# A change to a kernel

A Trainium2 kernel in raw Bass. Each change is traced through the code before it is run; then its result is given, and at the end why.

## The inputs

From the reference program:

~~~python
kernel_name = 'mk_adj_preln_d1_adj_r2_10f0ae'
_drawn_inputs = setup_inputs
def setup_inputs(seed: int=0):
    np.random.seed(seed)
    _w = jnp.asarray
    def _rec_inputs():
        import jax
        import jax.numpy as jnp
        _gk = jax.random.key(seed)
        x = -0.0001538 + 1 * jax.random.normal(jax.random.fold_in(_gk, 1), (128, 128, 384), jnp.float32)
        _w = (1.0 + jnp.arange(128, dtype=jnp.float32)) ** (-0.5)
        _w = _w / _w.mean()
        _pij = jnp.clip(0.125 * _w[:, None] * _w[None, :], 0.0, 1.0)
        _a = jax.random.uniform(jax.random.fold_in(_gk, 2), (128, 128, 128)) < _pij
        _a = jnp.logical_or(_a, jnp.swapaxes(_a, -1, -2))
        _a = jnp.logical_or(_a, jnp.eye(128, dtype=bool))
        _af = _a.astype(jnp.float32)
        _af = _af * jax.random.uniform(jax.random.fold_in(_gk, 3), (128, 128, 128), jnp.float32, 0.05, 4.42607)
        adj = _af
        return (x, adj)
    x, adj = _rec_inputs()
    def _L0_gnn_setup():
        import jax, jax.numpy as jnp
        import numpy as np
        NUM_HEADS = 12
        HIDDEN = 384
        HEAD = HIDDEN // NUM_HEADS
        SCALE = HIDDEN ** (-0.5)
        key = jax.random.key(seed)
        ks = jax.random.split(key, 8)
        B, N = (16, 256)
        std = HIDDEN ** (-0.5)
        return {'x': jax.random.normal(ks[0], (B, N, HIDDEN), dtype=jnp.float32), 'encoding_bias': jax.random.normal(ks[1], (B, N, N), dtype=jnp.float32), 'Wq': jax.random.normal(ks[2], (HIDDEN, HIDDEN), dtype=jnp.float32) * std, 'Wk': jax.random.normal(ks[3], (HIDDEN, HIDDEN), dtype=jnp.float32) * std, 'Wv': jax.random.normal(ks[4], (HIDDEN, HIDDEN), dtype=jnp.float32) * std, 'bv': jax.random.normal(ks[5], (HIDDEN,), dtype=jnp.float32) * 0.01, 'Wo': jax.random.normal(ks[6], (HIDDEN, HIDDEN), dtype=jnp.float32) * std, 'bo': jax.random.normal(ks[7], (HIDDEN,), dtype=jnp.float32) * 0.01}
    _L0_gnn_all = _L0_gnn_setup()
    _L0_gnn_in = {k: v for k, v in _L0_gnn_all.items() if k in ('Wq', 'Wk', 'Wv', 'bv', 'Wo', 'bo')}
    del _L0_gnn_all
    return {'x': x, 'adj': adj, 'L0_gnn_Wq': _L0_gnn_in['Wq'], 'L0_gnn_Wk': _L0_gnn_in['Wk'], 'L0_gnn_Wv': _L0_gnn_in['Wv'], 'L0_gnn_bv': _L0_gnn_in['bv'], 'L0_gnn_Wo': _L0_gnn_in['Wo'], 'L0_gnn_bo': _L0_gnn_in['bo']}
def setup_inputs(seed=0):
    import zlib
    import numpy as np
    out = dict(_drawn_inputs(seed))
    spreads = {}
    factors = {'L0_gnn_Wq': 3.928, 'L0_gnn_Wk': 3.898, 'L0_gnn_bv': 5.599, 'L0_gnn_bo': 6.18}
    for name, (base, spread) in spreads.items():
        noise = np.random.default_rng([zlib.crc32(name.encode()), seed]).standard_normal(out[name].shape)
        drawn = base * np.exp(spread * noise) if base else spread * noise
        out[name] = jnp.asarray(drawn.astype(out[name].dtype))
    for name, factor in factors.items():
        out[name] = (out[name] * factor).astype(out[name].dtype)
    return out
~~~

## The kernel

This version passes the check below. Parts that the changes do not touch are left out, as marked.

~~~python
from contextlib import ExitStack
import concourse.bass as bass
from concourse import mybir
F32 = mybir.dt.float32
F32R = mybir.dt.float32r
ALU = mybir.AluOpType
ACT = mybir.ActivationFunctionType
AX_X = mybir.AxisListType.X
HEADS = 12
PAIR = 2
RING = 4
X_RING = 12
V_RING = 8
ASIDE_RING = 3
EPS = 1e-5
DMA = 16
SQUARE = 32
BANKS = 4
EVEN_USES = ["h_t0", "h_t1", "qk0", "o", "qk1", "qk2", "v"]
ODD_USES = ["av0", "av1", "qk0", "o", "qk1", "qk2", "v"]
USES = [(0, name) for name in EVEN_USES] + [(1, name) for name in ODD_USES]
AHEAD = {"av0": -5, "av1": -4, "h_t0": 4, "h_t1": 5, "o": -5, "v": 2}
BY_PE = 3
LAST_TILES = (0, 2, 1)
TURN, SCORE = "turn", "score"
TILE_BANKS = {3: ((TURN, 2), (TURN, 0), (TURN, 0)), 2: ((SCORE, 0), (SCORE, 1), (SCORE, 2)),
              1: ((SCORE, 0), (SCORE, 1), (SCORE, 2))}
AV_BANKS = {6: (TURN, 3), 5: (TURN, 1), 4: (SCORE, 3), 3: (TURN, 3), 2: (TURN, 1)}
LAST_AV_BANKS = ((TURN, 3), (TURN, 2), (SCORE, 0))
O_BANKS = {7: (TURN, 0), 6: (TURN, 2), 5: (TURN, 1), 4: (TURN, 2), 3: (TURN, 0), 2: (SCORE, 3), 1: (TURN, 0)}
EXP_ORDER = [t * 4 + j for half in (0, 2) for t in range(3) for j in (half, half + 1)]
def turn(step, name):
    return step // 2 * len(USES) + USES.index((step % 2, name))
def first_of(step):
    return step - step % PAIR
def attention_layer(nc, x, adj, wq_t, wk_t, wv_t, wo_t, bv, bo, out):
    graphs, nodes, width = x.shape
    head = width // HEADS
    tiles = width // 128
    quads = 128 // head
    scale = float(width) ** -0.5
    squares = nodes // SQUARE
    qk_tiles = 2 * tiles
    halves = 2
    def there(graph):
        return 0 <= graph < graphs
    def landed(graph, ring):
        return DMA * (graph // ring + 1)
    def wait(eng, semaphore, value):
        if value > 0:
            eng.wait_ge(semaphore, value)
    with ExitStack() as ctx:
        def sb(name, shape, dtype=F32):
            return ctx.enter_context(nc.sbuf_tensor(name, [128, *shape], dtype))
        def sem(name):
            return ctx.enter_context(nc.semaphore(name))
        identity = sb("identity", [128])
# ... lines 58 to 66 left out
        x_in = sb("x_in", [X_RING, width])
# ... lines 68 to 72 left out
        var_eps = sb("var_eps", [RING, 1])
        minus_mean = sb("minus_mean", [RING, 1])
        rstd = sb("rstd", [RING, 1])
        h_rows = sb("h_rows", [2, width])
        h_hi = sb("h_hi", [2, tiles, PAIR, nodes], F32R)
        h_lo = sb("h_lo", [2, tiles, PAIR, nodes], F32R)
        qk_t = sb("qk_t", [2, qk_tiles, PAIR, nodes])
        v_rows = sb("v_rows", [V_RING, width])
        scores = sb("scores", [2, tiles, quads, nodes])
# ... lines 82 to 90 left out
        o_lo = sb("o_lo", [2, tiles, nodes], F32R)
        aside = [nc.dram_tensor(f"aside{n}", [128, HEADS * nodes], F32, kind="Internal").ap()
                 for n in range(ASIDE_RING)]
        ps_scores = [ctx.enter_context(nc.psum_tensor(f"ps_scores{j}", [128, 512], F32))
                     for j in range(quads)]
        ps_turn = [ctx.enter_context(nc.psum_tensor(f"ps_turn{n}", [128, 512], F32))
                   for n in range(BANKS)]
# ... lines 98 to 102 left out
        s_stored = [sem(f"s_stored{s}") for s in range(RING)]
        s_aside = [sem(f"s_aside{s}") for s in range(ASIDE_RING)]
        s_moved = [sem(f"s_moved{s}") for s in range(2)]
        s_fetched_last = sem("s_fetched_last")
        s_blank = sem("s_blank")
        s_constants = sem("s_constants")
        s_small = sem("s_small")
        s_h = sem("s_h")
        s_x_bo = sem("s_x_bo")
        s_attn = sem("s_attn")
        s_h_t = sem("s_h_t")
        s_qk = sem("s_qk")
        s_v = sem("s_v")
        s_scores = sem("s_scores")
        s_av = sem("s_av")
        s_o = sem("s_o")
        s_w_hi = sem("s_w_hi")
        s_h_hi = sem("s_h_hi")
# ... lines 121 to 127 left out
        s_h_lo = sem("s_h_lo")
# ... lines 129 to 141 left out
        def rows(dram, graph):
            return dram[bass.ds(graph, 1), :, :].rearrange("g n d -> n (g d)")
        def in_bank(step, name):
            return ps_turn[turn(step, name) % BANKS]
        def last_bank(kind_and_number):
            kind, number = kind_and_number
            return ps_turn[number] if kind == TURN else ps_scores[number]
        def o_bank(graph):
            if graphs - graph in O_BANKS:
                return last_bank(O_BANKS[graphs - graph])
            return in_bank(graph + 5, "o")
        def squares_of(bank):
            return bank[:].rearrange("p (h i a) -> p i h a", h=quads, i=squares)
        def attn_tile(graph, t):
            return attn_t[:, graph % 2, :, t * quads:(t + 1) * quads, :]
        def weight_parts(n, c):
            return w_names.index(n) * tiles + c + 1 if n in "qk" else qk_tiles + w_names.index(n) - 1
        def channels(n, c):
            return slice(c * 128, (c + 1) * 128) if n in "qk" else slice(0, width)
        def h_bank(graph):
            if graph < 4:
                return ps_scores[graph]
            return in_bank(first_of(graph) - 4, f"h_t{graph % 2}")
        def av_bank(graph):
            if graphs - graph in AV_BANKS:
                return last_bank(AV_BANKS[graphs - graph])
            return in_bank(first_of(graph) + 5, f"av{graph % 2}")
        def by_tile(bank):
            return bank[:, 0:width].rearrange("p (t n) -> p t n", t=tiles)
        @block.sync
        def _(sp):
            def load_x(graph):
                wait(sp, s_x_bo, graph - X_RING + 1)
                place = graph % X_RING
                sp.dma_start(x_in[:, place, :], rows(x, graph)).then_inc(s_x[place], DMA)
            def load_adj(graph):
                wait(sp, s_biased, quads * (graph - RING + 1))
                place = graph % RING
                sp.dma_start(adj_in[:, place, :], rows(adj, graph)).then_inc(s_adj[place], DMA)
            def store(graph):
                place = graph % RING
                sp.wait_ge(s_out, graph + 1)
                sp.dma_start(rows(out, graph), out_rows[:, place, :]).then_inc(s_stored[place], DMA)
            def put_aside(graph):
                place = graph % ASIDE_RING
                sp.wait_ge(s_turned, graph + 1)
                if there(graph - ASIDE_RING):
                    sp.wait_ge(s_moved[(graph - ASIDE_RING) % 2], landed(graph - ASIDE_RING, 2))
                places = aside[place].rearrange("(j a) (i f) -> i a j f", j=squares, i=squares)
                for i in range(squares):
                    sp.dma_start(places[i], turned[i * SQUARE:(i + 1) * SQUARE, graph % 2, :, :, :].rearrange(
                        "a j h n -> a j (h n)")).then_inc(s_aside[place], DMA)
            def step(s):
                if there(s + 3):
                    load_adj(s + 3)
                if there(s - 5):
                    store(s - 5)
                if there(s + 10):
                    load_x(s + 10)
                if there(s - 1):
                    put_aside(s - 1)
            def fetch_last(graph):
                place = graph % ASIDE_RING
                sp.wait_ge(s_aside[place], squares * landed(graph, ASIDE_RING))
                sp.wait_ge(s_av, graph - 1)
                sp.dma_start(attn_t[:, graph % 2, :, :, :].rearrange("p i h n -> p (i h n)"),
                             aside[place]).then_inc(s_fetched_last, DMA)
            def load_weights(n, w):
                sp.dma_start(w_full[n][:], w.rearrange("(t p) n -> p t n", p=128)).then_inc(s_weights[n], DMA)
            load_x(0)
            load_x(1)
# ... lines 213 to 216 left out
            load_weights("v", wv_t)
            sp.dma_start(bv_rows[:], bv.partition_broadcast(128)).then_inc(s_bv, DMA)
            load_x(4)
            load_adj(0)
            load_x(5)
            load_adj(1)
            sp.dma_start(bo_rows[:], bo.partition_broadcast(128)).then_inc(s_bo, DMA)
            load_weights("o", wo_t)
            load_adj(2)
            for graph in range(6, 10):
                load_x(graph)
            for s in range(graphs - 2):
                step(s)
# ... lines 230 to 232 left out
            for place in range(RING):
                sp.wait_ge(s_stored[place], DMA * (graphs // RING))
        @block.gpsimd
        def _(pool):
            def scale_of_h(graph):
                place = graph % RING
                pool.wait_ge(s_stats, graph + 1)
                nc.gpsimd.tensor_tensor(var_eps[:, place, :], mean_var[:, place, 1:2], eps_column[:],
                                        ALU.add).then_inc(s_small, 1)
                nc.gpsimd.tensor_tensor(minus_mean[:, place, :], mean_var[:, place, 0:1], minus_one[:],
                                        ALU.mult).then_inc(s_small, 1)
            def root_of_h(graph):
                place = graph % RING
                pool.wait_ge(s_small, 3 * graph + 2)
                nc.gpsimd.tensor_tensor(rstd[:, place, :], var_eps[:, place, :], minus_half[:],
                                        ALU.pow).then_inc(s_small, 1)
            def make_h(graph):
                pool.wait_ge(s_small, 3 * graph + 3)
                wait(pool, s_h_t, graph - 1)
                nc.gpsimd.tensor_scalar(h_rows[:, graph % 2, :], x_in[:, graph % X_RING, :],
                                        minus_mean[:, graph % RING, :], rstd[:, graph % RING, :],
                                        ALU.add, ALU.mult).then_inc(s_h, 1)
            def add_bo(graph):
                if graph == 0:
                    pool.wait_ge(s_bo, DMA)
                wait(pool, s_out, graph - RING + 1)
                nc.gpsimd.tensor_tensor(x_bo[:, graph % RING, :], x_in[:, graph % X_RING, :], bo_rows[:],
                                        ALU.add).then_inc(s_x_bo, 1)
            def normalise(graph):
                pool.wait_ge(s_factor, graph + 1)
                b = graph % 2
                for t in range(tiles):
                    of = slice(t * quads, (t + 1) * quads)
                    nc.gpsimd.tensor_tensor(
                        probs[:, b, of, :], probs[:, b, of, :],
                        factor[:, b, of].unsqueeze(2).to_broadcast([128, quads, nodes]),
                        ALU.mult).then_inc(s_attn, 1)
            def normalise_last(graph, t):
                pool.wait_ge(s_factor, graph + 1)
                of = slice(t * quads, (t + 1) * quads)
                nc.gpsimd.tensor_tensor(
                    probs[:, graph % 2, of, :], probs[:, graph % 2, of, :],
                    factor[:, graph % 2, of].unsqueeze(2).to_broadcast([128, quads, nodes]),
                    ALU.mult).then_inc(s_attn, 1)
            def bias_v(graph):
                if graph == 0:
                    pool.wait_ge(s_bv, DMA)
                pool.wait_ge(s_v_raw, graph + 1)
                nc.gpsimd.tensor_tensor(v_rows[:, graph % V_RING, :], v_rows[:, graph % V_RING, :],
                                        bv_rows[:], ALU.add).then_inc(s_v_out, 1)
            def step(s):
                if there(s - 1):
                    normalise(s - 1)
                if there(s + 7):
                    scale_of_h(s + 7)
                if there(s + 6):
                    make_h(s + 6)
                if there(s + 7):
                    root_of_h(s + 7)
                if there(s - 2):
                    add_bo(s - 2)
                if there(s + 1):
                    bias_v(s + 1)
            nc.gpsimd.memset(identity[:], 0.0).then_inc(s_blank, 1)
            nc.gpsimd.memset(minus_half[:], -0.5).then_inc(s_constants, 1)
            nc.gpsimd.memset(minus_one[:], -1.0).then_inc(s_constants, 1)
            nc.gpsimd.memset(eps_column[:], EPS).then_inc(s_constants, 1)
            pool.wait_ge(s_blank, 1)
            nc.gpsimd.affine_select(out=identity[:], in_=identity[:], compare_op=ALU.not_equal,
                                    fill=1.0, base=0, pattern=[[-1, 128]],
                                    channel_multiplier=1).then_inc(s_constants, 1)
            pool.wait_ge(s_constants, 4)
            for graph in range(4):
                scale_of_h(graph)
                root_of_h(graph)
                make_h(graph)
            scale_of_h(4)
            root_of_h(4)
            make_h(4)
            scale_of_h(5)
            root_of_h(5)
            for s in range(-1, graphs - 2):
                step(s)
            normalise(graphs - 3)
# ... lines 317 to 323 left out
        @block.tensor
        def _(pe):
            def made(step, name):
                if name in AHEAD:
                    return there(step + AHEAD[name]) and not (step < 0 and name in ("h_t0", "h_t1"))
                return there(first_of(step) + PAIR)
            def bank(s, name):
                before = turn(s, name) - BANKS
                while before >= turn(-4, EVEN_USES[0]):
                    odd, n = USES[before % len(USES)]
                    step = before // len(USES) * 2 + odd
                    if made(step, n):
                        if n in ("av0", "av1"):
                            pe.wait_ge(s_o_lo, step + AHEAD[n] + 1)
                        elif n == "o":
                            pe.wait_ge(s_out, step + AHEAD[n] + 1)
                        elif n in ("h_t0", "h_t1"):
                            pe.wait_ge(s_h_lo, step + AHEAD[n] + 1)
                        elif n == "v":
                            pe.wait_ge(s_v_raw, step + AHEAD[n] + 1)
                        else:
                            pe.wait_ge(s_qk_out, tiles * (step + PAIR) + int(n[-1]) + 1)
                        break
                    before -= BANKS
                return in_bank(s, name)
            def split_product(ps, left, right):
                parts = [(0, 0), (0, 1), (1, 0)]
                for t in range(tiles):
                    for n, (a, b) in enumerate(parts):
                        last = nc.tensor.matmul(ps, left(a, t), right(b, t), start=(t == 0 and n == 0),
                                                stop=(t == tiles - 1 and n == len(parts) - 1))
                return last
            def wait_for_weight(graph, n, c):
                if graph == 0:
                    pe.wait_ge(s_w_lo, weight_parts(n, c))
            def transpose_h(graph):
                ps = h_bank(graph)
                if graph >= 4:
                    bank(first_of(graph) - 4, f"h_t{graph % 2}")
                pe.wait_ge(s_h, graph + 1)
                for t in range(tiles):
                    last = nc.tensor.transpose(ps[:, t * nodes:(t + 1) * nodes],
                                               h_rows[:, graph % 2, t * 128:(t + 1) * 128], identity[:])
                last.then_inc(s_h_t, 1)
            def project_qk(s, n):
                first = first_of(s) + PAIR
                tile = s % PAIR * tiles + n
                buffer = first // PAIR % 2
                ps = bank(s, f"qk{n}")
                pe.wait_ge(s_h_lo, first + PAIR)
                name, c = w_names[tile // tiles], tile % tiles
                wait_for_weight(first, name, c)
                split_product(ps[:, 0:PAIR * nodes],
                              lambda a, t: (w_hi, w_lo)[a][name][:, t, c * 128:(c + 1) * 128],
                              lambda b, t: (h_hi, h_lo)[b][:, buffer, t, :, :]).then_inc(s_qk, 1)
            def project_v(s):
                graph = s + AHEAD["v"]
                buffer = graph // PAIR % 2
                ps = bank(s, "v")
                pe.wait_ge(s_h_lo, graph + 1)
                wait_for_weight(graph, "v", 0)
                split_product(ps[:, 0:width],
                              lambda a, t: (h_hi, h_lo)[a][:, buffer, t, graph % PAIR, :],
                              lambda b, t: (w_hi, w_lo)[b]["v"][:, t, :]).then_inc(s_v, 1)
            def make_scores(graph):
                buffer = graph // PAIR % 2
                pe.wait_ge(s_qk_out, tiles * (first_of(graph) + PAIR))
                if graph == 0:
                    pe.wait_ge(s_h_lo, 4)
                for t in range(tiles):
                    for j in range(quads):
                        if t == 0:
                            wait(pe, s_biased, quads * (graph - 1) + j + 1)
                        of = slice(j * head, (j + 1) * head)
                        last = nc.tensor.matmul(ps_scores[j][:, t * nodes:(t + 1) * nodes],
                                                qk_t[of, buffer, t, graph % PAIR, :],
                                                qk_t[of, buffer, tiles + t, graph % PAIR, :],
                                                start=True, stop=True)
                        if t == tiles - 1:
                            last.then_inc(s_scores, 1)
            def attend_tile(graph, ps, t):
                for j in range(quads):
                    c = (t * quads + j) * head
# ... lines 407 to 416 left out
            def attend(s, name):
                graph = s + AHEAD[name]
                ps = bank(s, name)
                pe.wait_ge(s_moved[graph % 2], landed(graph, 2))
                attend_to(graph, ps)
# ... lines 422 to 427 left out
            def project_out(s):
                product_out(s + AHEAD["o"], bank(s, "o"))
# ... lines 430 to 435 left out
            def finish():
# ... lines 437 to 485 left out
                pe.wait_ge(s_last_dve, 2)
                attend_tile(g - 1, last_bank(LAST_AV_BANKS[2]), LAST_TILES[2]).then_inc(s_av, 1)
                pe.wait_ge(s_out, g - 2)
                ps = o_bank(g - 1)
# ... lines 490 to 496 left out
            def step(s):
                pair_ahead = there(first_of(s) + PAIR)
                if s % 2 and there(s - 5):
                    attend(s, "av0")
                    attend(s, "av1")
                if there(s):
                    make_scores(s)
                if s % 2 == 0 and there(s + 4):
                    transpose_h(s + 4)
                    transpose_h(s + 5)
                if pair_ahead:
                    project_qk(s, 0)
                if there(s - 5):
                    project_out(s)
                if pair_ahead:
                    project_qk(s, 1)
                    project_qk(s, 2)
                if there(s + 2):
                    project_v(s)
# ... lines 516 to 532 left out
        def _(act):
            def round_weight(n, c):
                if c == 0:
                    act.wait_ge(s_weights[n], DMA)
                nc.scalar.activation(w_hi[n][:, :, channels(n, c)], w_full[n][:, :, channels(n, c)], ACT.Copy,
                                     scale=scale if n == "q" else 1.0).then_inc(s_w_hi, 1)
            def round_h(graph):
                first = first_of(graph)
                act.wait_ge(s_h_t, graph + 1)
                wait(act, s_qk, tiles * (first - PAIR))
                wait(act, s_v, first - PAIR)
                nc.scalar.activation(h_hi[:, graph // PAIR % 2, :, graph % PAIR, :],
                                     by_tile(h_bank(graph)), ACT.Relu).then_inc(s_h_hi, 1)
            def copy_qk(s, n):
                first = first_of(s) + PAIR
                tile = s % PAIR * tiles + n
                act.wait_ge(s_qk, tiles * first + tile + 1)
                wait(act, s_scores, quads * (first - PAIR))
                nc.scalar.activation(qk_t[:, first // PAIR % 2, tile, :, :],
                                     in_bank(s, f"qk{n}")[:, 0:PAIR * nodes].rearrange(
                                         "p (g n) -> p g n", g=PAIR),
                                     ACT.Copy).then_inc(s_qk_out, 1)
            def copy_v(s):
                graph = s - 1 + AHEAD["v"]
                act.wait_ge(s_v, graph + 1)
                wait(act, s_av, graph - V_RING + 1)
                nc.scalar.activation(v_rows[:, graph % V_RING, :], in_bank(s - 1, "v")[:, 0:width],
                                     ACT.Copy).then_inc(s_v_raw, 1)
            def exponentials(graph, places):
                b = graph % 2
                for place in places:
                    h = EXP_ORDER[place]
                    if graph < graphs - 1:
                        if place == 0:
                            wait(act, s_turned, graph - 1)
                    elif place in (0, 2, 4):
                        act.wait_ge(s_last_t, h // quads + 1)
                    if place % (HEADS // halves) == 0:
                        act.wait_ge(s_biased, quads * graph
                                    + quads // halves * (place // (HEADS // halves) + 1))
                    last = nc.scalar.activation(probs[:, b, h, :], scores[:, b, h // quads, h % quads, :],
                                                ACT.Exp, scale=-1.0,
                                                bias=minus_max[:, b, h // quads, h % quads:h % quads + 1],
                                                accum_out=sums[:, b, h:h + 1])
                    if place == HEADS - 1:
                        last.then_inc(s_exp, 1)
            def fetch(graph):
                b = graph % 2
                place = graph % ASIDE_RING
                act.wait_ge(s_aside[place], squares * landed(graph, ASIDE_RING))
                wait(act, s_av, graph - 1)
                act.dma_start(attn_t[:, b, :, :, :].rearrange("p i h n -> p (i h n)"),
                             aside[place]).then_inc(s_moved[b], DMA)
            def round_o(graph):
                act.wait_ge(s_av, graph + 1)
                wait(act, s_o, graph - 1)
                nc.scalar.activation(o_hi[:, graph % 2, :, :], by_tile(av_bank(graph)),
                                     ACT.Copy).then_inc(s_o_hi, 1)
# ... lines 591 to 595 left out
            def finish():
# ... lines 597 to 619 left out
                for n, t in enumerate(LAST_TILES):
                    act.wait_ge(s_av, g + n)
                    if n == 0:
                        act.wait_ge(s_o, g - 2)
                    nc.scalar.activation(o_hi[:, (g - 1) % 2, t, :],
                                         last_bank(LAST_AV_BANKS[n])[:, t * nodes:(t + 1) * nodes],
                                         ACT.Copy).then_inc(s_o_hi, 1)
            def step(s):
                pair_ahead = there(first_of(s) + PAIR)
                if there(s - 1):
                    exponentials(s - 1, (11,))
                if s % 2 == 0 and there(s - 3):
                    fetch(s - 3)
                if s % 2 and there(s - 5):
                    round_o(s - 5)
                if there(s + 1):
                    copy_v(s)
                if s % 2 and there(s - 4):
                    round_o(s - 4)
                if s == -1:
                    round_h(3)
                if s % 2 == 0 and there(s + 4):
                    round_h(s + 4)
                    round_h(s + 5)
                if there(s):
                    exponentials(s, (0,))
                if pair_ahead:
                    copy_qk(s, 0)
                if there(s):
                    exponentials(s, range(1, 7))
                if pair_ahead:
                    copy_qk(s, 1)
                if s % 2 and there(s - 3):
                    fetch(s - 3)
                if there(s):
                    exponentials(s, (7, 8))
                if pair_ahead:
                    copy_qk(s, 2)
                if there(s):
                    exponentials(s, (9, 10))
# ... lines 660 to 677 left out
        def _(dve):
            def rest_of_weight(n, c):
                of = (slice(None), slice(None), channels(n, c))
                dve.wait_ge(s_w_hi, weight_parts(n, c))
                if n == "q":
                    nc.vector.scalar_tensor_tensor(out=w_lo[n][of], in0=w_full[n][of], scalar=scale,
                                                   in1=w_hi[n][of].bitcast(F32), op0=ALU.mult,
                                                   op1=ALU.subtract).then_inc(s_w_lo, 1)
                else:
                    nc.vector.tensor_tensor(w_lo[n][of], w_full[n][of], w_hi[n][of].bitcast(F32),
                                            ALU.subtract).then_inc(s_w_lo, 1)
            def statistics(graph):
                place = graph % X_RING
                dve.wait_ge(s_x[place], landed(graph, X_RING))
                nc.vector.bn_stats(bn_parts[:, graph % RING, :], x_in[:, place, :]).then_inc(s_parts, 1)
            def mean(graph):
                place = graph % RING
                dve.wait_ge(s_parts, graph + 1)
                wait(dve, s_h, graph - RING + 1)
                nc.vector.bn_aggr(mean_var[:, place, :], bn_parts[:, place, :]).then_inc(s_stats, 1)
            def rest_of_h(graph):
                of = (slice(None), graph // PAIR % 2, slice(None), graph % PAIR, slice(None))
                dve.wait_ge(s_h_hi, graph + 1)
                nc.vector.scalar_tensor_tensor(
                    out=h_lo[of], in0=by_tile(h_bank(graph)), scalar=0.0,
                    in1=h_hi[of].bitcast(F32), op0=ALU.max, op1=ALU.subtract).then_inc(s_h_lo, 1)
            def bias_scores(graph, j):
                place = graph % RING
                if j == 0:
                    dve.wait_ge(s_adj[place], landed(graph, RING))
                    wait(dve, s_exp, graph - 1)
                dve.wait_ge(s_scores, quads * graph + j + 1)
                for t in range(tiles):
                    last = nc.vector.tensor_tensor_reduce(
                        out=scores[:, graph % 2, t, j, :], in0=ps_scores[j][:, t * nodes:(t + 1) * nodes],
                        in1=adj_in[:, place, :], scale=-1.0, scalar=3.0e38, op0=ALU.add, op1=ALU.min,
                        accum_out=minus_max[:, graph % 2, t, j:j + 1])
                last.then_inc(s_biased, 1)
            def zero_rows(graph):
                of = scores[:, graph % 2, :, :, :].rearrange("p t j m -> p (t j) m")
                dve.wait_ge(s_biased, quads * (graph + 1))
                nc.vector.tensor_reduce(max_abs[:, graph % 2, :], of, AX_X, ALU.max,
                                        apply_absolute_value=True).then_inc(s_abs, 1)
            def turn_squares(graph):
                b = graph % 2
                dve.wait_ge(s_attn, tiles * (graph + 1))
                if there(graph - 2):
                    dve.wait_ge(s_aside[(graph - 2) % ASIDE_RING], squares * landed(graph - 2, ASIDE_RING))
                nc.vector.transpose(turned[:, b, :, :, :].rearrange("p j h n -> p h j n"),
                                    probs[:, b, :, :].rearrange("p h (j n) -> p h j n", j=squares)
                                    ).then_inc(s_turned, 1)
            def invert(graph):
                b = graph % 2
                dve.wait_ge(s_exp, graph + 1)
                nc.vector.reciprocal(inverse[:, b, :], sums[:, b, :]).then_inc(s_inverse, 1)
            def factors(graph):
                b = graph % 2
                dve.wait_ge(s_inverse, graph + 1)
                dve.wait_ge(s_abs, graph + 1)
                wait(dve, s_attn, tiles * (graph - 1))
                nc.vector.scalar_tensor_tensor(out=factor[:, b, :], in0=max_abs[:, b, :], scalar=0.0,
                                               in1=inverse[:, b, :], op0=ALU.is_gt,
                                               op1=ALU.mult).then_inc(s_factor, 1)
            def rest_of_o(graph):
                dve.wait_ge(s_o_hi, graph + 1)
                nc.vector.tensor_tensor(o_lo[:, graph % 2, :, :], by_tile(av_bank(graph)),
                                        o_hi[:, graph % 2, :, :].bitcast(F32),
                                        ALU.subtract).then_inc(s_o_lo, 1)
# ... lines 746 to 806 left out
            def step(s):
                if there(s - 1):
                    invert(s - 1)
                if there(s + 8):
                    statistics(s + 8)
                if there(s - 1):
                    factors(s - 1)
                if there(s + 8):
                    mean(s + 8)
                if s % 2 and there(s - 5):
                    rest_of_o(s - 5)
                    rest_of_o(s - 4)
                if there(s):
                    bias_scores(s, 0)
                    bias_scores(s, 1)
                if s % 2 == 0 and there(s + 4):
                    rest_of_h(s + 4)
                    rest_of_h(s + 5)
                if there(s):
                    bias_scores(s, 2)
                    bias_scores(s, 3)
                if there(s - 1):
                    turn_squares(s - 1)
                if there(s - 5):
                    make_out(s - 5)
                if there(s):
                    zero_rows(s)
            def first_statistics(graph):
                statistics(graph)
                mean(graph)
# ... lines 837 to 847 left out
            rest_of_weight("v", 0)
            rest_of_h(2)
            first_statistics(4)
            first_statistics(5)
            first_statistics(6)
            rest_of_h(3)
            for s in range(-1, graphs - 2):
                step(s)
# ... lines 856 to 858 left out
_INS = ["x", "adj", "L0_gnn_Wq", "L0_gnn_Wk", "L0_gnn_Wv", "L0_gnn_Wo", "L0_gnn_bv", "L0_gnn_bo"]
def kernel(**inputs):
# ... lines 861 to 865 left out
    for name in _INS:
# ... lines 867 to 871 left out
        args.append(nc.dram_tensor(f"in_{name}", a.shape, mybir.dt.from_np(a.dtype), kind="ExternalInput").ap())
    shape = inputs["x"].shape
    args.append(nc.dram_tensor("out_rows_dram", shape, F32, kind="ExternalOutput").ap())
# ... lines 875 to 878 left out
~~~

## The check

Each version is built for the chip and then run in the instruction-level simulator with its race detector on. The run must end, and the outputs must be finite and agree with the reference within bounds. A version can fail by a data race, a semaphore race, a deadlock, NaN or inf, wrong values, a read of memory that it has not written, or a refusal by the build. The simulator fills memory that was never written with NaN and refuses most reads of bytes that still belong to an earlier tile.

## Change 1, to the kernel above

~~~diff
--- before.py
+++ after.py
@@ -9,25 +9,26 @@
 HEADS = 12
 PAIR = 2
 RING = 4
-X_RING = 12
+X_RING = 14
 V_RING = 8
 ASIDE_RING = 3
 EPS = 1e-5
 DMA = 16
 SQUARE = 32
 BANKS = 4
-EVEN_USES = ["h_t0", "h_t1", "qk0", "o", "qk1", "qk2", "v"]
+EVEN_USES = ["qk0", "o", "qk1", "qk2", "v"]
 ODD_USES = ["av0", "av1", "qk0", "o", "qk1", "qk2", "v"]
 USES = [(0, name) for name in EVEN_USES] + [(1, name) for name in ODD_USES]
-AHEAD = {"av0": -5, "av1": -4, "h_t0": 4, "h_t1": 5, "o": -5, "v": 2}
+AHEAD = {"av0": -5, "av1": -4, "o": -5, "v": 2}
+H_BY_PE = 6
 BY_PE = 3
 LAST_TILES = (0, 2, 1)
 TURN, SCORE = "turn", "score"
-TILE_BANKS = {3: ((TURN, 2), (TURN, 0), (TURN, 0)), 2: ((SCORE, 0), (SCORE, 1), (SCORE, 2)),
+TILE_BANKS = {3: ((TURN, 0), (TURN, 2), (TURN, 2)), 2: ((SCORE, 0), (SCORE, 1), (SCORE, 2)),
               1: ((SCORE, 0), (SCORE, 1), (SCORE, 2))}
-AV_BANKS = {6: (TURN, 3), 5: (TURN, 1), 4: (SCORE, 3), 3: (TURN, 3), 2: (TURN, 1)}
-LAST_AV_BANKS = ((TURN, 3), (TURN, 2), (SCORE, 0))
-O_BANKS = {7: (TURN, 0), 6: (TURN, 2), 5: (TURN, 1), 4: (TURN, 2), 3: (TURN, 0), 2: (SCORE, 3), 1: (TURN, 0)}
+AV_BANKS = {6: (TURN, 1), 5: (TURN, 3), 4: (SCORE, 3), 3: (TURN, 1), 2: (TURN, 3)}
+LAST_AV_BANKS = ((TURN, 1), (TURN, 0), (SCORE, 0))
+O_BANKS = {7: (TURN, 2), 6: (TURN, 0), 5: (TURN, 3), 4: (TURN, 0), 3: (TURN, 2), 2: (SCORE, 3), 1: (TURN, 2)}
 EXP_ORDER = [t * 4 + j for half in (0, 2) for t in range(3) for j in (half, half + 1)]
 def turn(step, name):
     return step // 2 * len(USES) + USES.index((step % 2, name))
@@ -74,8 +75,10 @@
         minus_mean = sb("minus_mean", [RING, 1])
         rstd = sb("rstd", [RING, 1])
         h_rows = sb("h_rows", [2, width])
-        h_hi = sb("h_hi", [2, tiles, PAIR, nodes], F32R)
-        h_lo = sb("h_lo", [2, tiles, PAIR, nodes], F32R)
+        h_turned = sb("h_turned", [2, squares, SQUARE, tiles])
+        h_moved = sb("h_moved", [2, nodes, tiles])
+        h_hi = sb("h_hi", [2, PAIR, nodes, tiles], F32R)
+        h_lo = sb("h_lo", [2, PAIR, nodes, tiles], F32R)
         qk_t = sb("qk_t", [2, qk_tiles, PAIR, nodes])
         v_rows = sb("v_rows", [V_RING, width])
         scores = sb("scores", [2, tiles, quads, nodes])
@@ -91,6 +94,8 @@
         o_lo = sb("o_lo", [2, tiles, nodes], F32R)
         aside = [nc.dram_tensor(f"aside{n}", [128, HEADS * nodes], F32, kind="Internal").ap()
                  for n in range(ASIDE_RING)]
+        h_aside = [nc.dram_tensor(f"h_aside{n}", [128, width], F32, kind="Internal").ap()
+                   for n in range(ASIDE_RING)]
         ps_scores = [ctx.enter_context(nc.psum_tensor(f"ps_scores{j}", [128, 512], F32))
                      for j in range(quads)]
         ps_turn = [ctx.enter_context(nc.psum_tensor(f"ps_turn{n}", [128, 512], F32))
@@ -103,6 +108,8 @@
         s_stored = [sem(f"s_stored{s}") for s in range(RING)]
         s_aside = [sem(f"s_aside{s}") for s in range(ASIDE_RING)]
         s_moved = [sem(f"s_moved{s}") for s in range(2)]
+        s_h_aside = [sem(f"s_h_aside{s}") for s in range(ASIDE_RING)]
+        s_h_moved = [sem(f"s_h_moved{s}") for s in range(2)]
         s_fetched_last = sem("s_fetched_last")
         s_blank = sem("s_blank")
         s_constants = sem("s_constants")
@@ -111,6 +118,8 @@
         s_x_bo = sem("s_x_bo")
         s_attn = sem("s_attn")
         s_h_t = sem("s_h_t")
+        s_h_turned = sem("s_h_turned")
+        s_h_rest = sem("s_h_rest")
         s_qk = sem("s_qk")
         s_v = sem("s_v")
         s_scores = sem("s_scores")
@@ -159,9 +168,18 @@
         def channels(n, c):
             return slice(c * 128, (c + 1) * 128) if n in "qk" else slice(0, width)
         def h_bank(graph):
-            if graph < 4:
-                return ps_scores[graph]
-            return in_bank(first_of(graph) - 4, f"h_t{graph % 2}")
+            return ps_scores[graph] if graph < 4 else in_bank(graph - 4, "o")
+        def h_landed(graph, ring):
+            return DMA * ((graph - H_BY_PE) // ring + 1)
+        def h_place(graph, ring):
+            return (graph - H_BY_PE) % ring
+        def wait_for_h_lo(eng, graph):
+            if graph < H_BY_PE:
+                eng.wait_ge(s_h_lo, graph + 1)
+            else:
+                eng.wait_ge(s_h_rest, graph - H_BY_PE + 1)
+        def h_part(part, graph):
+            return part[:, graph // PAIR % 2, graph % PAIR, :, :]
         def av_bank(graph):
             if graphs - graph in AV_BANKS:
                 return last_bank(AV_BANKS[graphs - graph])
@@ -196,10 +214,30 @@
                     load_adj(s + 3)
                 if there(s - 5):
                     store(s - 5)
-                if there(s + 10):
-                    load_x(s + 10)
+                if there(s + 12):
+                    load_x(s + 12)
+                if there(s + 5) and s + 5 >= H_BY_PE:
+                    fetch_h(s + 5)
+                if there(s + 6):
+                    put_h_aside(s + 6)
                 if there(s - 1):
                     put_aside(s - 1)
+            def put_h_aside(graph):
+                n = h_place(graph, ASIDE_RING)
+                sp.wait_ge(s_h_turned, graph - H_BY_PE + 1)
+                if graph - ASIDE_RING >= H_BY_PE:
+                    sp.wait_ge(s_h_moved[h_place(graph - ASIDE_RING, 2)], h_landed(graph - ASIDE_RING, 2))
+                places = h_aside[n].rearrange("(j a) (i f) -> i a j f", j=squares, i=squares)
+                for i in range(squares):
+                    sp.dma_start(places[i], h_turned[i * SQUARE:(i + 1) * SQUARE, h_place(graph, 2), :, :, :
+                                                     ].rearrange("a j n t -> a j (n t)")).then_inc(s_h_aside[n], DMA)
+            def fetch_h(graph):
+                n = h_place(graph, ASIDE_RING)
+                sp.wait_ge(s_h_aside[n], squares * h_landed(graph, ASIDE_RING))
+                if graph - 2 >= H_BY_PE:
+                    sp.wait_ge(s_h_rest, graph - 2 - H_BY_PE + 1)
+                sp.dma_start(h_moved[:, h_place(graph, 2), :, :].rearrange("p n t -> p (n t)"),
+                             h_aside[n]).then_inc(s_h_moved[h_place(graph, 2)], DMA)
             def fetch_last(graph):
                 place = graph % ASIDE_RING
                 sp.wait_ge(s_aside[place], squares * landed(graph, ASIDE_RING))
@@ -223,7 +261,7 @@
             sp.dma_start(bo_rows[:], bo.partition_broadcast(128)).then_inc(s_bo, DMA)
             load_weights("o", wo_t)
             load_adj(2)
-            for graph in range(6, 10):
+            for graph in range(6, 12):
                 load_x(graph)
             for s in range(graphs - 2):
                 step(s)
@@ -248,10 +286,18 @@
                                         ALU.pow).then_inc(s_small, 1)
             def make_h(graph):
                 pool.wait_ge(s_small, 3 * graph + 3)
-                wait(pool, s_h_t, graph - 1)
+                if graph - 2 >= H_BY_PE:
+                    pool.wait_ge(s_h_turned, graph - 2 - H_BY_PE + 1)
+                else:
+                    wait(pool, s_h_t, graph - 1)
                 nc.gpsimd.tensor_scalar(h_rows[:, graph % 2, :], x_in[:, graph % X_RING, :],
                                         minus_mean[:, graph % RING, :], rstd[:, graph % RING, :],
                                         ALU.add, ALU.mult).then_inc(s_h, 1)
+            def rest_of_h(graph):
+                pool.wait_ge(s_h_hi, graph + 1)
+                nc.gpsimd.scalar_tensor_tensor(
+                    out=h_part(h_lo, graph), in0=h_moved[:, h_place(graph, 2), :, :], scalar=0.0,
+                    in1=h_part(h_hi, graph).bitcast(F32), op0=ALU.max, op1=ALU.subtract).then_inc(s_h_rest, 1)
             def add_bo(graph):
                 if graph == 0:
                     pool.wait_ge(s_bo, DMA)
@@ -283,12 +329,14 @@
             def step(s):
                 if there(s - 1):
                     normalise(s - 1)
+                if there(s + 8):
+                    scale_of_h(s + 8)
                 if there(s + 7):
-                    scale_of_h(s + 7)
-                if there(s + 6):
-                    make_h(s + 6)
-                if there(s + 7):
-                    root_of_h(s + 7)
+                    make_h(s + 7)
+                if there(s + 8):
+                    root_of_h(s + 8)
+                if there(s + 4) and s + 4 >= H_BY_PE:
+                    rest_of_h(s + 4)
                 if there(s - 2):
                     add_bo(s - 2)
                 if there(s + 1):
@@ -302,15 +350,12 @@
                                     fill=1.0, base=0, pattern=[[-1, 128]],
                                     channel_multiplier=1).then_inc(s_constants, 1)
             pool.wait_ge(s_constants, 4)
-            for graph in range(4):
+            for graph in range(H_BY_PE):
                 scale_of_h(graph)
                 root_of_h(graph)
                 make_h(graph)
-            scale_of_h(4)
-            root_of_h(4)
-            make_h(4)
-            scale_of_h(5)
-            root_of_h(5)
+            scale_of_h(H_BY_PE)
+            root_of_h(H_BY_PE)
             for s in range(-1, graphs - 2):
                 step(s)
             normalise(graphs - 3)
@@ -324,8 +369,10 @@
         @block.tensor
         def _(pe):
             def made(step, name):
+                if name == "o" and step in (0, 1):
+                    return True
                 if name in AHEAD:
-                    return there(step + AHEAD[name]) and not (step < 0 and name in ("h_t0", "h_t1"))
+                    return there(step + AHEAD[name])
                 return there(first_of(step) + PAIR)
             def bank(s, name):
                 before = turn(s, name) - BANKS
@@ -335,10 +382,10 @@
                     if made(step, n):
                         if n in ("av0", "av1"):
                             pe.wait_ge(s_o_lo, step + AHEAD[n] + 1)
+                        elif n == "o" and step in (0, 1):
+                            wait_for_h_lo(pe, step + 4)
                         elif n == "o":
                             pe.wait_ge(s_out, step + AHEAD[n] + 1)
-                        elif n in ("h_t0", "h_t1"):
-                            pe.wait_ge(s_h_lo, step + AHEAD[n] + 1)
                         elif n == "v":
                             pe.wait_ge(s_v_raw, step + AHEAD[n] + 1)
                         else:
@@ -357,9 +404,7 @@
                 if graph == 0:
                     pe.wait_ge(s_w_lo, weight_parts(n, c))
             def transpose_h(graph):
-                ps = h_bank(graph)
-                if graph >= 4:
-                    bank(first_of(graph) - 4, f"h_t{graph % 2}")
+                ps = h_bank(graph) if graph < 4 else bank(graph - 4, "o")
                 pe.wait_ge(s_h, graph + 1)
                 for t in range(tiles):
                     last = nc.tensor.transpose(ps[:, t * nodes:(t + 1) * nodes],
@@ -370,20 +415,20 @@
                 tile = s % PAIR * tiles + n
                 buffer = first // PAIR % 2
                 ps = bank(s, f"qk{n}")
-                pe.wait_ge(s_h_lo, first + PAIR)
+                wait_for_h_lo(pe, first + PAIR - 1)
                 name, c = w_names[tile // tiles], tile % tiles
                 wait_for_weight(first, name, c)
                 split_product(ps[:, 0:PAIR * nodes],
                               lambda a, t: (w_hi, w_lo)[a][name][:, t, c * 128:(c + 1) * 128],
-                              lambda b, t: (h_hi, h_lo)[b][:, buffer, t, :, :]).then_inc(s_qk, 1)
+                              lambda b, t: (h_hi, h_lo)[b][:, buffer, :, :, t]).then_inc(s_qk, 1)
             def project_v(s):
                 graph = s + AHEAD["v"]
                 buffer = graph // PAIR % 2
                 ps = bank(s, "v")
-                pe.wait_ge(s_h_lo, graph + 1)
+                wait_for_h_lo(pe, graph)
                 wait_for_weight(graph, "v", 0)
                 split_product(ps[:, 0:width],
-                              lambda a, t: (h_hi, h_lo)[a][:, buffer, t, graph % PAIR, :],
+                              lambda a, t: (h_hi, h_lo)[a][:, buffer, graph % PAIR, :, t],
                               lambda b, t: (w_hi, w_lo)[b]["v"][:, t, :]).then_inc(s_v, 1)
             def make_scores(graph):
                 buffer = graph // PAIR % 2
@@ -501,9 +546,8 @@
                     attend(s, "av1")
                 if there(s):
                     make_scores(s)
-                if s % 2 == 0 and there(s + 4):
+                if s + 4 < H_BY_PE:
                     transpose_h(s + 4)
-                    transpose_h(s + 5)
                 if pair_ahead:
                     project_qk(s, 0)
                 if there(s - 5):
@@ -538,11 +582,18 @@
                                      scale=scale if n == "q" else 1.0).then_inc(s_w_hi, 1)
             def round_h(graph):
                 first = first_of(graph)
-                act.wait_ge(s_h_t, graph + 1)
+                if graph < H_BY_PE:
+                    act.wait_ge(s_h_t, graph + 1)
+                else:
+                    act.wait_ge(s_h_moved[h_place(graph, 2)], h_landed(graph, 2))
                 wait(act, s_qk, tiles * (first - PAIR))
                 wait(act, s_v, first - PAIR)
-                nc.scalar.activation(h_hi[:, graph // PAIR % 2, :, graph % PAIR, :],
-                                     by_tile(h_bank(graph)), ACT.Relu).then_inc(s_h_hi, 1)
+                if graph < H_BY_PE:
+                    nc.scalar.activation(h_part(h_hi, graph).rearrange("p n t -> p t n"),
+                                         by_tile(h_bank(graph)), ACT.Relu).then_inc(s_h_hi, 1)
+                else:
+                    nc.scalar.activation(h_part(h_hi, graph), h_moved[:, h_place(graph, 2), :, :],
+                                         ACT.Relu).then_inc(s_h_hi, 1)
             def copy_qk(s, n):
                 first = first_of(s) + PAIR
                 tile = s % PAIR * tiles + n
@@ -636,11 +687,8 @@
                     copy_v(s)
                 if s % 2 and there(s - 4):
                     round_o(s - 4)
-                if s == -1:
-                    round_h(3)
-                if s % 2 == 0 and there(s + 4):
+                if there(s + 4):
                     round_h(s + 4)
-                    round_h(s + 5)
                 if there(s):
                     exponentials(s, (0,))
                 if pair_ahead:
@@ -696,11 +744,20 @@
                 wait(dve, s_h, graph - RING + 1)
                 nc.vector.bn_aggr(mean_var[:, place, :], bn_parts[:, place, :]).then_inc(s_stats, 1)
             def rest_of_h(graph):
-                of = (slice(None), graph // PAIR % 2, slice(None), graph % PAIR, slice(None))
                 dve.wait_ge(s_h_hi, graph + 1)
                 nc.vector.scalar_tensor_tensor(
-                    out=h_lo[of], in0=by_tile(h_bank(graph)), scalar=0.0,
-                    in1=h_hi[of].bitcast(F32), op0=ALU.max, op1=ALU.subtract).then_inc(s_h_lo, 1)
+                    out=h_part(h_lo, graph).rearrange("p n t -> p t n"), in0=by_tile(h_bank(graph)), scalar=0.0,
+                    in1=h_part(h_hi, graph).bitcast(F32).rearrange("p n t -> p t n"),
+                    op0=ALU.max, op1=ALU.subtract).then_inc(s_h_lo, 1)
+            def turn_h(graph):
+                dve.wait_ge(s_h, graph + 1)
+                if graph - 2 >= H_BY_PE:
+                    dve.wait_ge(s_h_aside[h_place(graph - 2, ASIDE_RING)],
+                                squares * h_landed(graph - 2, ASIDE_RING))
+                nc.vector.transpose(
+                    h_turned[:, h_place(graph, 2), :, :, :].rearrange("p j n t -> p t j n"),
+                    h_rows[:, graph % 2, :].rearrange("p (t j n) -> p t j n", t=tiles, j=squares)
+                    ).then_inc(s_h_turned, 1)
             def bias_scores(graph, j):
                 place = graph % RING
                 if j == 0:
@@ -807,24 +864,22 @@
             def step(s):
                 if there(s - 1):
                     invert(s - 1)
-                if there(s + 8):
-                    statistics(s + 8)
+                if there(s + 9):
+                    statistics(s + 9)
                 if there(s - 1):
                     factors(s - 1)
-                if there(s + 8):
-                    mean(s + 8)
+                if there(s + 9):
+                    mean(s + 9)
+                if there(s + 6) and s >= 0:
+                    turn_h(s + 6)
                 if s % 2 and there(s - 5):
                     rest_of_o(s - 5)
                     rest_of_o(s - 4)
                 if there(s):
-                    bias_scores(s, 0)
-                    bias_scores(s, 1)
-                if s % 2 == 0 and there(s + 4):
+                    for j in range(quads):
+                        bias_scores(s, j)
+                if 0 <= s and s + 4 < H_BY_PE:
                     rest_of_h(s + 4)
-                    rest_of_h(s + 5)
-                if there(s):
-                    bias_scores(s, 2)
-                    bias_scores(s, 3)
                 if there(s - 1):
                     turn_squares(s - 1)
                 if there(s - 5):
@@ -848,8 +903,8 @@
             rest_of_weight("v", 0)
             rest_of_h(2)
             first_statistics(4)
-            first_statistics(5)
-            first_statistics(6)
+            for graph in range(5, 8):
+                first_statistics(graph)
             rest_of_h(3)
             for s in range(-1, graphs - 2):
                 step(s)
~~~

### Trace

1. Hunks in order.
- Constants: `X_RING` 12→14. `h_t0/h_t1` leave `EVEN_USES` and `AHEAD`, so `len(USES)` goes 14→12. `H_BY_PE = 6` is new, and the tail bank tables are renumbered.
- Buffers: `h_turned`, `h_moved` and DRAM `h_aside` are new; `h_hi/h_lo` become `[2, PAIR, nodes, tiles]`.
- Semaphores: `s_h_aside[3]`, `s_h_moved[2]`, `s_h_turned`, `s_h_rest`.
- Helpers: `h_bank`, `h_landed`, `h_place`, `wait_for_h_lo`, `h_part`.
- SP: `load_x(s + 12)`, `put_h_aside`, `fetch_h`, prologue loads to 11.
- Pool: wait in `make_h`, new `rest_of_h`, everything one graph earlier.
- PE: `made`, `bank`, `transpose_h` for graphs under 6, strided operands.
- ACT: `round_h` from PSUM or `h_moved`, one graph per step.
- DVE: `turn_h`, `statistics(s + 9)`, `rest_of_h` only below 6.

2. Does the new route transpose correctly? The 32×32 transpose puts `h_rows[32i+n, 128t+32j+a]` at `h_turned[32i+a, j, n, t]`. `places[i]` sends that to row `32j+a`, column `96i+3n+t`. The flat `h_moved` view reads row p, column `3*node+t`, which is `h[node, 128t+p]`. PE takes `[:, buffer, :, :, t]` and `[:, buffer, graph % PAIR, :, t]`. The layout is right; each `places[i]` and its source are 32×4×96.

3. PSUM turns. With 12 uses the bank is fixed per name. Even: qk0→0, o→1, qk1→2, qk2→3, v→0. Odd: av0→1, av1→2, qk0→3, o→0, qk1→1, qk2→2, v→3. Graphs 4 and 5 borrow the "o" turns of steps 0 and 1, idle because `project_out` starts at s=5.
- Graph 4: bank 1, turn 1. Looking back finds (-1,"qk1"), and PE waits `s_qk_out` ≥ 5.
- Graph 5: bank 0, turn 8. It finds (0,"v") and waits `s_v_raw` ≥ 3, which ACT's `copy_v(1)` gives before `round_h(5)`.
- Next user of bank 1, (1,"qk1"), turn 9: av0 at step 1 is not made, then (0,"o") waits `s_h_lo` ≥ 5.
- Next user of bank 0, (2,"qk0"), turn 12: waits `s_h_lo` ≥ 6.
Transposes precede that step's qk0, but in another bank, so the issue-order swap is harmless.

4. Tail tables. Old step 125 used banks av0 3, av1 0, qk0 1, o 2; new ones are 1, 2, 3, 0. The map is 3→1, 0→2, 1→3, 2→0; step 124 gives the same map (qk0 2→0, o 3→1, qk1 0→2, qk2 1→3). Every TURN entry of `TILE_BANKS`, `AV_BANKS`, `LAST_AV_BANKS` and `O_BANKS` follows it. The body of `finish` is left out; nothing printed contradicts the relabelling.

5. Are `h_rows` slots reused too early? `make_h(6)` waits `s_h_t` ≥ 5 (transpose 4), `make_h(7)` ≥ 6, and `make_h(8)` waits `s_h_turned` ≥ 1, the read of graph 6. `turn_h(graph)` waits `s_h` ≥ graph+1. Both directions are ordered.

6. The new rings.
- `h_turned`: `turn_h(8)` waits `s_h_aside[0]` ≥ 64, four DMAs of 16 for graph 6.
- `h_aside`: `put_h_aside(9)`, place 0, waits `s_h_moved[0]` ≥ 16, the fetch of 6.
- `h_moved`: `fetch_h(8)` waits `s_h_rest` ≥ 1. That Pool instruction waited `s_h_hi` ≥ 7, so ACT has read too.
Four DMAs share one semaphore, but only the full sum is waited for, and the next round on that place starts after it. This satisfies the Trainium skill's DMA page, where only the full increment means that data has landed.

7. `h_hi/h_lo` reuse. `round_h(6)` overwrites buffer 1 (graphs 2, 3) after `s_qk` ≥ 12 and `s_v` ≥ 4; those come from PE steps 0 and 1. Pool's `rest_of_h(6)` follows through `s_h_hi`. `project_qk(4, n)` waits `s_h_rest` ≥ 2, and Pool made graph 7 at its step 3. No gap appears.

8. Could start-up deadlock? Pool step -1 stops in `make_h(6)` for transpose 4 in PE step 0, which needs `s_qk_out` 6, `s_h_lo` 4 and `s_h` 5, none later on Pool. DVE step 0 stops in `turn_h(6)` for `make_h(6)`; PE reaches transpose 4 after `make_scores(0)`, whose `s_biased` wait is for value ≤ 0. Pool step 0 needs transpose 5: PE step 1 needs `s_biased` of graph 0 (DVE step 0) and `s_v_raw` 3 (ACT step 1). DVE step 1's `turn_h(7)` follows. In the prologue, `mean(7)` needs `make_h(3)`, which needs `s_h_t` ≥ 2. All resolve.

9. Middle trip s. ACT's `round_h(s+4)` needs `fetch_h(s+4)` from SP step s-1, fed by the put of SP step s-2. That SP step's `load_x(s+11)` needs `add_bo(s-3)`, on Pool step s-1, after `rest_of_h(s+3)`, which needs ACT step s-1. Each edge goes back a step. At the end `put_h_aside(127)` falls at s=121, `fetch_h(127)` at 122, `round_h(127)` at 123; all loops reach 125.

10. x and statistics. The 14-place ring makes `load_x(s+12)` wait for `s_x_bo` ≥ s-1, as before. Prologue statistics cover 0 to 7 and step -1 starts at 8; Pool scales 0 to 6, then 7. `mean(s+9)` waits `make_h(s+5)`, Pool step s-2. Counts agree.

11. A PE step at s=-1, if there is one, would now run `transpose_h(3)`. Does the prologue also do it? If PE steps start at -2, the old even branch did 2 and 3 in step(-2), and the new one does 2 then 3, once each. If they start at -1 with 3 in the prologue, `s_h_t` would run one ahead. Those PE lines are left out, so this stays open. `make_h(5)` waiting for `s_h_t` ≥ 4 causes no cycle in either layout.

12. Legality. `nc.gpsimd.scalar_tensor_tensor` touches only SBUF, which GpSimd may do; the Trainium skill does not say whether the instruction is refused there. The F32R matmul operands now step 3 elements in later dims, an element step along the partition, which the SBUF page describes as ordinary. The transpose output steps 3 with three free dims. Added SBUF is 9216 bytes; a rough sum of visible and implied buffers is near 198 KB of about 213 KB.

13. Weighing. No printed line gives a race, a cycle or a wrong index. The remaining doubts are the hidden PE start (step 11) and acceptance of the Pool instruction and strided F32R operands (step 12). The riskiest new access is graph 5's transpose into the borrowed "o" bank, closed by `wait_for_h_lo(pe, step + 4)` in `bank`. A pass is the forecast.

Verdict before the run: it passes the check (chance of passing: 75 in 100).

### Result

The version was refused by the build.

~~~text
ValueError: I-2765: Engine Pool is invalid for TensorScalarPtr instruction. Must be DVE. A scalar_tensor_tensor runs only on the Vector engine (DVE), and the compiler refuses the program. Use nc.vector.scalar_tensor_tensor
  line 273, in attention_layer: @block.gpsimd
  line 360, in _: step(s)
  line 339, in step: rest_of_h(s + 4)
  line 298, in rest_of_h: nc.gpsimd.scalar_tensor_tensor(
~~~

## Trying a fix

The message names Pool and `TensorScalarPtr`: `nc.gpsimd.scalar_tensor_tensor` is refused because that instruction runs only on DVE. Change 1 added it in Pool's `rest_of_h`. Its call first passes `s + 4 >= H_BY_PE` at s=2, for graph 6. Step 12 raised this doubt but left it open. A repair has to keep `max(h_moved, 0) - h_hi` on a legal engine, after ACT has counted `s_h_hi`, and still count `s_h_rest` once per graph for `fetch_h` and PE. Splitting it into two Pool instructions would need an intermediate result and one more wait. DVE already runs the same operation for graphs under 6, so graphs from 6 join it at the same place in its step. No other printed Pool line uses this instruction.

~~~diff
--- before.py
+++ after.py
@@ -294,9 +294,4 @@
                                         minus_mean[:, graph % RING, :], rstd[:, graph % RING, :],
                                         ALU.add, ALU.mult).then_inc(s_h, 1)
-            def rest_of_h(graph):
-                pool.wait_ge(s_h_hi, graph + 1)
-                nc.gpsimd.scalar_tensor_tensor(
-                    out=h_part(h_lo, graph), in0=h_moved[:, h_place(graph, 2), :, :], scalar=0.0,
-                    in1=h_part(h_hi, graph).bitcast(F32), op0=ALU.max, op1=ALU.subtract).then_inc(s_h_rest, 1)
             def add_bo(graph):
                 if graph == 0:
@@ -336,6 +331,4 @@
                 if there(s + 8):
                     root_of_h(s + 8)
-                if there(s + 4) and s + 4 >= H_BY_PE:
-                    rest_of_h(s + 4)
                 if there(s - 2):
                     add_bo(s - 2)
@@ -750,4 +743,9 @@
                     in1=h_part(h_hi, graph).bitcast(F32).rearrange("p n t -> p t n"),
                     op0=ALU.max, op1=ALU.subtract).then_inc(s_h_lo, 1)
+            def rest_of_moved_h(graph):
+                dve.wait_ge(s_h_hi, graph + 1)
+                nc.vector.scalar_tensor_tensor(
+                    out=h_part(h_lo, graph), in0=h_moved[:, h_place(graph, 2), :, :], scalar=0.0,
+                    in1=h_part(h_hi, graph).bitcast(F32), op0=ALU.max, op1=ALU.subtract).then_inc(s_h_rest, 1)
             def turn_h(graph):
                 dve.wait_ge(s_h, graph + 1)
@@ -881,4 +879,6 @@
                 if 0 <= s and s + 4 < H_BY_PE:
                     rest_of_h(s + 4)
+                elif there(s + 4) and s + 4 >= H_BY_PE:
+                    rest_of_moved_h(s + 4)
                 if there(s - 1):
                     turn_squares(s - 1)
~~~

DVE accepts the instruction, and operands and counts stay the same. DVE step s now waits for `round_h(s + 4)`, fed by `fetch_h(s + 4)` of SP step s-1 and `turn_h(s + 4)` of DVE step s-2; its slot needs `s_h_rest` for graph s+2, also from DVE step s-2. No cycle appears, and the last graph, 127, falls at s=123. The refused build may hide other faults: the left-out PE start could transpose graph 3 twice, and the strided F32R operands are untried. A pass remains likelier. Chance of passing: 71 in 100.

The patched version passed the check.

The run confirms that the build accepts the low part of h on DVE, and that the rest of change 1 passes; the patched version was not run on a chip. The patch cures the fault. It gives up having Pool make the low part for graphs from 6 on, and DVE's step now waits for `round_h(s + 4)`. Two Pool instructions, a `tensor_scalar` and a `tensor_tensor`, are another mend, untested here.

## Why change 1 failed

The rule comes from the message: a scalar_tensor_tensor belongs to the Vector engine alone, whatever memory its operands lie in. In the kernel before the change, every printed one stands under `nc.vector`, in `rest_of_weight`, `rest_of_h` and `factors`. That placement protected the low part of h.

On a chip. The build refuses this version, so no program exists and nothing reaches a chip.

The trace in hindsight. Step 12 went wrong. It named `nc.gpsimd.scalar_tensor_tensor`, checked only that its operands lie in SBUF, and moved on. Whether the engine has the instruction was left open, and step 13 carried it as a mere doubt.

The printed code gave a sign. The printed Pool code before the change uses `tensor_tensor`, `tensor_scalar`, `memset` and `affine_select`, and no scalar_tensor_tensor. That does not prove the refusal, but it made this the riskiest line, ahead of the borrowed "o" bank that step 13 chose.

The recounted turns, waits and bytes in steps 3, 5 to 8 and 10, and the 9216 bytes of step 12, hold. One sentence of step 9 does not: not each edge goes back a step, since SP step s-1 waits for Pool step s-1, which waits for ACT step s-1. Only the chain as a whole, from ACT step s to ACT step s-1, goes back one, and that is enough against a cycle. Step 1 says too much of Pool: only `scale_of_h`, `make_h` and `root_of_h` move one graph earlier, while `normalise`, `add_bo` and `bias_v` keep their places.

Two other doubts are settled as far as the check goes. The patched version keeps the F32R operands that step 3 elements (step 12) and the left-out PE start (step 11) as they were, and it passes.

To carry over. When a change moves an operation to another engine's queue, check that this engine has that instruction, apart from whether it can reach the operands' memory. scalar_tensor_tensor is refused on Pool, while the same instruction is accepted on the Vector engine.
